# A change to a kernel

A Trainium2 kernel in Tile. Each change is traced through the code before it is run; then its result is given, and at the end why.

## The inputs

From the reference program:

~~~python
kernel_name = 'mk_prb_d1_jaxref_r8_c9dc63'
_drawn_inputs = setup_inputs
def setup_inputs(seed: int=0):
    np.random.seed(seed)
    _w = jnp.asarray
    def _L0_attn_setup():
        import jax, jax.numpy as jnp
        import numpy as np
        HEADS = 16
        SCALE = 8.0
        EPS = 1e-12
        def _l2norm(t):
            n = jnp.sqrt(jnp.sum(t * t, axis=-1, keepdims=True))
            return t / jnp.maximum(n, EPS)
        key = jax.random.key(seed)
        k0, k1, k2, k3, k4 = jax.random.split(key, 5)
        b, n, d = (1, 512, 128)
        w_scale = 1.0 / np.sqrt(d)
        return {'x': jax.random.normal(k0, (b, n, d), dtype=jnp.float32), 'Wq': jax.random.normal(k1, (d, d), dtype=jnp.float32) * w_scale, 'Wk': jax.random.normal(k2, (d, d), dtype=jnp.float32) * w_scale, 'Wv': jax.random.normal(k3, (d, d), dtype=jnp.float32) * w_scale, 'Wo': jax.random.normal(k4, (d, d), dtype=jnp.float32) * w_scale}
    _L0_attn_in = _L0_attn_setup()
    def _L0_ffn_setup():
        import jax, jax.numpy as jnp
        import numpy as np
        B, S, H, M, E, K = (4, 256, 128, 512, 8, 2)
        key = jax.random.key(seed)
        ks = jax.random.split(key, 6)
        x = jax.random.normal(ks[0], (B, S, H), dtype=jnp.float32)
        Wr = jax.random.normal(ks[1], (E, H), dtype=jnp.float32) * (1.0 / np.sqrt(H))
        W1 = jax.random.normal(ks[2], (E, M, H), dtype=jnp.float32) * np.sqrt(2.0 / (H + M))
        b1 = jax.random.normal(ks[3], (E, M), dtype=jnp.float32) * 1e-06
        W2 = jax.random.normal(ks[4], (E, H, M), dtype=jnp.float32) * np.sqrt(2.0 / (H + M))
        b2 = jax.random.normal(ks[5], (E, H), dtype=jnp.float32) * 1e-06
        return {'x': x, 'Wr': Wr, 'W1': W1, 'b1': b1, 'W2': W2, 'b2': b2}
    _L0_ffn_in = _L0_ffn_setup()
    _d = {'L0_attn_x': _L0_attn_in['x'], 'L0_attn_Wq': _L0_attn_in['Wq'], 'L0_attn_Wk': _L0_attn_in['Wk'], 'L0_attn_Wv': _L0_attn_in['Wv'], 'L0_attn_Wo': _L0_attn_in['Wo'], 'L0_ffn_Wr': _L0_ffn_in['Wr'], 'L0_ffn_W1': _L0_ffn_in['W1'], 'L0_ffn_b1': _L0_ffn_in['b1'], 'L0_ffn_W2': _L0_ffn_in['W2'], 'L0_ffn_b2': _L0_ffn_in['b2']}
    _x0 = _d['L0_attn_x']
    _d['L0_attn_x'] = jax.random.normal(jax.random.fold_in(jax.random.key(seed), 1), (16, 512, 128), dtype=_x0.dtype)
    del _x0
    return _d
def setup_inputs(seed=0):
    import zlib
    import numpy as np
    out = dict(_drawn_inputs(seed))
    spreads = {}
    factors = {}
    for name, (base, spread) in spreads.items():
        noise = np.random.default_rng([zlib.crc32(name.encode()), seed]).standard_normal(out[name].shape)
        drawn = base * np.exp(spread * noise) if base else spread * noise
        out[name] = jnp.asarray(drawn.astype(out[name].dtype))
    for name, factor in factors.items():
        out[name] = (out[name] * factor).astype(out[name].dtype)
    return out
~~~

## The kernel

This version passes the check below.

~~~python
from contextlib import ExitStack
import concourse.bass as bass
import concourse.tile as tile
from concourse import mybir
from concourse.bass import ts
from concourse.masks import make_identity
from concourse._compat import with_exitstack
F32 = mybir.dt.float32
AF = mybir.ActivationFunctionType
ALU = mybir.AluOpType
AX = mybir.AxisListType
PSUM = bass.MemoryType.PSUM
HEADS = 16
SCALE = 8.0
L2_EPS = 1e-12
LN_EPS = 1e-5
@with_exitstack
def attention_moe_kernel(
    ctx: ExitStack,
    tc: tile.TileContext,
    x: bass.AP,
    wq: bass.AP,
    wk: bass.AP,
    wv: bass.AP,
    wo: bass.AP,
    wrT: bass.AP,
    w1T: bass.AP,
    b1T: bass.AP,
    w2T: bass.AP,
    b2: bass.AP,
    out: bass.AP,
):
    nc = tc.nc
    B, S, D = x.shape
    E = wrT.shape[1]
    M = w1T.shape[2]
    P = 128
    NC = S // P
    NM = M // P
    DH = D // HEADS
    VW = 32
    NQKV = 3 * D + E
    NG = 4
    GB = 4
    LAG = 1
    const = ctx.enter_context(tc.tile_pool(name="const", bufs=1))
    keep = ctx.enter_context(tc.tile_pool(name="keep", bufs=1))
    x_sb = []
    def load_x(b):
        t = keep.tile([P, NC, D], F32, tag=f"x{b}", name=f"x{b}")
        nc.sync.dma_start(t, x[b].rearrange("(c p) d -> p c d", p=P))
        x_sb.append(t)
    wall = const.tile([P, NQKV], F32, name="wall")
    wo_sb = const.tile([P, D], F32, name="wo_sb")
    b2_sb = const.tile([E, D], F32, name="b2_sb")
    b1_sb = const.tile([P, E, NM], F32, name="b1_sb")
    w1_sb = const.tile([P, E, M], F32, name="w1_sb")
    w2_sb = const.tile([P, E, NM, D], F32, name="w2_sb")
    for n, w in enumerate((wq, wk, wv)):
        nc.scalar.dma_start(wall[:, n * D : (n + 1) * D], w)
    nc.scalar.dma_start(wall[:, 3 * D :], wrT)
    nc.scalar.dma_start(wo_sb, wo)
    nc.scalar.dma_start(b2_sb, b2)
    for b in range(B):
        load_x(b)
    nc.sync.dma_start(b1_sb, b1T)
    for e in range(E):
        nc.sync.dma_start(w1_sb[:, e], w1T[:, e])
        nc.sync.dma_start(w2_sb[:, e], w2T[:, e])
    ident = const.tile([P, P], F32, name="ident")
    make_identity(nc, ident)
    hm4 = const.tile([P, NG, P // (NG * DH)], F32, name="hm4")
    nc.gpsimd.memset(hm4, 1.0)
    for sign, base in ((1, 0), (-1, DH - 1)):
        nc.gpsimd.affine_select(
            out=hm4,
            in_=hm4,
            compare_op=ALU.is_ge,
            fill=0.0,
            base=base,
            pattern=[[-sign * DH, NG], [-sign * NG * DH, P // (NG * DH)]],
            channel_multiplier=sign,
        )
    hmask = const.tile([P, NG], F32, name="hmask")
    nc.vector.tensor_reduce(hmask, hm4, AX.X, ALU.add)
    tri = const.tile([P, E, E], F32, name="tri")
    nc.gpsimd.memset(tri, 1.0)
    nc.gpsimd.affine_select(
        out=tri,
        in_=tri,
        compare_op=ALU.is_gt,
        fill=0.0,
        base=0,
        pattern=[[1, E], [-1, E]],
        channel_multiplier=0,
    )
    xnT = [keep.tile([P, S], F32, tag=f"xnT{b}", name=f"xnT{b}") for b in range(B)]
    w_all = keep.tile([P, B, NC, E], F32, name="w_all")
    mv = keep.tile([P, B * NC, 2], F32, name="mv")
    rstd = keep.tile([P, B * NC], F32, name="rstd")
    with ExitStack() as actx:
        actx.enter_context(tc.manual_schedule(engines={mybir.EngineType.PE}))
        pool = lambda name, bufs, **kw: actx.enter_context(
            tc.tile_pool(name=name, bufs=bufs, **kw)
        )
        p2 = pool("p2", 2)
        sm = pool("sm", 2)
        exp_p = pool("exp_p", 5)
        ps_sim = pool("ps_sim", 3, space=PSUM)
        ps_av = pool("ps_av", 1, space=PSUM)
        ps_m = pool("ps_m", 1, space=PSUM)
        def misc(name):
            return ps_m.tile([P, 512], F32, tag="misc", name=name)
        def stats(b0):
            for b in range(b0, b0 + GB):
                st = sm.tile([P, NC, 6], F32, tag="st", name=f"st{b}")
                for c in range(NC):
                    nc.vector.bn_stats(st[:, c], x_sb[b][:, c])
                    nc.vector.bn_aggr(mv[:, b * NC + c], st[:, c])
            cols = slice(b0 * NC, (b0 + GB) * NC)
            sd = sm.tile([P, GB * NC], F32, tag="sd", name=f"sd{b0}")
            nc.vector.tensor_scalar_add(sd, mv[:, cols, 1], LN_EPS)
            nc.scalar.activation(sd, sd, AF.Sqrt)
            nc.vector.reciprocal(rstd[:, cols], sd)
        vaugs = [
            const.tile([P, NC, HEADS, VW], F32, tag=f"vaug{n}", name=f"vaug{n}")
            for n in range(2)
        ]
        for t in vaugs:
            nc.gpsimd.memset(t, 0.0)
            nc.gpsimd.memset(t[:, :, :, DH : DH + 1], 1.0)
        live = {}
        def prep(b):
            st = live[b] = {}
            qkv = p2.tile([P, NC, NQKV], F32, tag="qkv", name=f"qkv{b}")
            vaug = vaugs[b % 2]
            qkn = p2.tile([P, NC, 2 * D], F32, tag="qkn", name=f"qkn{b}")
            qT = p2.tile([P, S], F32, tag="qT", name=f"qT{b}")
            kT = p2.tile([P, NG, S], F32, tag="kT", name=f"kT{b}")
            st.update(vaug=vaug, qT=qT, kT=kT)
            def norm():
                if b % GB == 0:
                    stats(b)
                xn = p2.tile([P, NC, D], F32, tag="xn", name=f"xn{b}")
                for c in range(NC):
                    i = b * NC + c
                    nc.vector.tensor_scalar(
                        xn[:, c], x_sb[b][:, c], mv[:, i, 0:1], rstd[:, i : i + 1],
                        ALU.subtract, ALU.mult,
                    )
                st["xn"] = xn
            def tx():
                pt = misc(f"xnt{b}")
                for c in range(NC):
                    nc.tensor.transpose(pt[:, ts(c, P)], st["xn"][:, c], ident)
                nc.vector.tensor_copy(xnT[b], pt)
            def proj(c):
                pp = misc(f"proj{b}_{c}")
                nc.tensor.matmul(
                    pp[:, :NQKV], xnT[b][:, ts(c, P)], wall, start=True, stop=True
                )
                nc.scalar.copy(qkv[:, c], pp[:, :NQKV])
            def l2norm():
                nc.gpsimd.tensor_copy(
                    vaug[:, :, :, 0:DH],
                    qkv[:, :, 2 * D : 3 * D].rearrange("p c (h d) -> p c h d", d=DH),
                )
                nc.gpsimd.tensor_mul(qkn, qkv[:, :, : 2 * D], qkv[:, :, : 2 * D])
                ss = sm.tile([P, NC, 2 * HEADS], F32, tag="ss", name=f"ss{b}")
                nc.vector.tensor_reduce(
                    ss, qkn.rearrange("p c (h d) -> p c h d", d=DH), AX.X, ALU.add
                )
                nc.vector.tensor_scalar_max(ss, ss, L2_EPS * L2_EPS)
                nc.scalar.activation(ss, ss, AF.Sqrt)
                rn = sm.tile([P, NC, 2 * HEADS], F32, tag="rn", name=f"rn{b}")
                nc.vector.reciprocal(rn, ss)
                nc.vector.tensor_mul(
                    qkn.rearrange("p c (h d) -> p c h d", d=DH),
                    qkv[:, :, : 2 * D].rearrange("p c (h d) -> p c h d", d=DH),
                    rn.unsqueeze(3).to_broadcast([P, NC, 2 * HEADS, DH]),
                )
            def tq():
                pt = misc(f"qt{b}")
                for c in range(NC):
                    nc.tensor.transpose(pt[:, ts(c, P)], qkn[:, c, :D], ident)
                nc.vector.tensor_copy(qT, pt)
            def tk():
                pt = misc(f"kt{b}")
                for c in range(NC):
                    nc.tensor.transpose(pt[:, ts(c, P)], qkn[:, c, D:], ident)
                nc.vector.tensor_copy(kT[:, NG - 1], pt)
                for r in range(NG):
                    nc.vector.tensor_scalar_mul(
                        kT[:, r], kT[:, NG - 1], hmask[:, r : r + 1]
                    )
            def route():
                lg = qkv[:, :, 3 * D :]
                four = [P, NC, E, E]
                this = lg.unsqueeze(3).to_broadcast(four)
                other = lg.unsqueeze(2).to_broadcast(four)
                gt = sm.tile(four, F32, tag="gt", name=f"gt{b}")
                eq = sm.tile(four, F32, tag="eq", name=f"eq{b}")
                nc.vector.tensor_tensor(gt, other, this, ALU.is_gt)
                nc.vector.tensor_tensor(eq, other, this, ALU.is_equal)
                nc.vector.tensor_mul(eq, eq, tri.unsqueeze(1).to_broadcast(four))
                nc.vector.tensor_add(gt, gt, eq)
                three = [P, NC, E]
                rank = sm.tile(three, F32, tag="rank", name=f"rank{b}")
                nc.vector.tensor_reduce(rank, gt, AX.X, ALU.add)
                mx = sm.tile([P, NC], F32, tag="mx", name=f"mx{b}")
                nc.vector.tensor_reduce(mx, lg, AX.X, ALU.max)
                pr = sm.tile(three, F32, tag="pr", name=f"pr{b}")
                nc.vector.tensor_sub(pr, lg, mx.unsqueeze(2).to_broadcast(three))
                nc.scalar.activation(pr, pr, AF.Exp)
                sel = sm.tile(three, F32, tag="sel", name=f"sel{b}")
                nc.vector.tensor_single_scalar(sel, rank, 1.5, ALU.is_lt)
                for k in range(2):
                    sums = sm.tile([P, NC], F32, tag="sums", name=f"sums{b}_{k}")
                    nc.vector.tensor_reduce(sums, pr, AX.X, ALU.add)
                    nc.vector.reciprocal(sums, sums)
                    to = w_all[:, b] if k else pr
                    nc.vector.tensor_mul(
                        to, pr, sums.unsqueeze(2).to_broadcast(three)
                    )
                    if not k:
                        nc.vector.tensor_mul(pr, pr, sel)
            def tw():
                pt = misc(f"wt{b}")
                for c in range(NC):
                    nc.tensor.transpose(pt[:E, ts(c, P)], w_all[:, b, c], ident)
                wT = p2.tile([E, S], F32, tag="wT", name=f"wT{b}")
                nc.scalar.copy(wT, pt[:E])
                st["wT"] = wT
            return [norm, tx] + [lambda c=c: proj(c) for c in range(NC)] + [
                l2norm, route, gap, gap, gap, tq, tk, tw,
            ]
        def gap():
            pass
        def part(b, r, av):
            oa = p2.tile([P, S], F32, tag="oa", name=f"oa{b}_{r}")
            nc.vector.tensor_copy(oa, av)
            def back():
                pt = misc(f"back{b}_{r}")
                for c in range(NC):
                    nc.tensor.transpose(pt[:, ts(c, P)], oa[:, ts(c, P)], ident)
                sums = pt.rearrange("p (a v) -> p a v", v=VW)
                den = sm.tile([P, NC * NG], F32, tag="den", name=f"den{b}_{r}")
                nc.vector.reciprocal(den, sums[:, :, DH])
                o = live[b]["o"].rearrange("p c (g r d) -> p (c g) r d", r=NG, d=DH)
                nc.vector.tensor_mul(
                    o[:, :, r],
                    sums[:, :, 0:DH],
                    den.unsqueeze(2).to_broadcast([P, NC * NG, DH]),
                )
            return [gap, back]
        def finish(b):
            st = live[b]
            oT = p2.tile([P, S], F32, tag="oT", name=f"oT{b}")
            def to():
                pt = misc(f"ot{b}")
                for c in range(NC):
                    nc.tensor.transpose(pt[:, ts(c, P)], st["o"][:, c], ident)
                nc.scalar.copy(oT, pt)
            def wout():
                po = misc(f"po{b}")
                for c in range(NC):
                    nc.tensor.matmul(
                        po[:, ts(c, P)], oT[:, ts(c, P)], wo_sb, start=True, stop=False
                    )
                    nc.tensor.matmul(
                        po[:, ts(c, P)], st["wT"][:, ts(c, P)], b2_sb,
                        start=False, stop=True,
                    )
                xb = x_sb[b].rearrange("p c d -> p (c d)")
                nc.vector.tensor_add(xb, po, xb)
                del live[b]
            return [gap, to, gap, wout]
        stages = (((0, 0),), ((1, 0), (3, (NC - 1) * P)), ((2, 0),))
        def scores(b, r, stage):
            st = live[b]
            blocks = stages[stage]
            width = sum((NC - j) * P for j, _ in blocks)
            halves = [
                ps_sim.tile([P, 2, S], F32, tag="sim", name=f"sim{b}_{r}_{stage}_{n}")
                for n in range(2)
            ]
            for j, col in blocks:
                for g in range(NG):
                    rows = slice(32 * g, 32 * g + 32)
                    nc.tensor.matmul(
                        halves[g // 2][:, g % 2, col : col + (NC - j) * P],
                        st["kT"][rows, r, ts(j, P)],
                        st["qT"][rows, j * P :],
                        start=True,
                        stop=True,
                    )
            exps = []
            for n, half in enumerate(halves):
                ex = exp_p.tile([P, 2, S], F32, tag="ex", name=f"ex{b}_{r}_{stage}_{n}")
                nc.scalar.activation(
                    ex[:, :, :width], half[:, :, :width], AF.Exp, scale=SCALE
                )
                for _, col in blocks:
                    diag = ex[:, :, col : col + P]
                    nc.gpsimd.affine_select(
                        out=diag,
                        in_=diag,
                        compare_op=ALU.is_ge,
                        fill=0.0,
                        base=0,
                        pattern=[[0, 2], [1, P]],
                        channel_multiplier=-1,
                    )
                exps.append(ex)
            return exps
        def weigh(b, r, stage, ex, av):
            vaug = live[b]["vaug"]
            for j, col in stages[stage]:
                for g in range(NG):
                    nc.tensor.matmul(
                        av[32 * g : 32 * g + VW, j * P :],
                        vaug[:, j, NG * g + r],
                        ex[g // 2][:, g % 2, col : col + (NC - j) * P],
                        start=(j == 0),
                        stop=(j == 2),
                    )
        for step in prep(0):
            step()
        pending = []
        ends, steps = [], []
        def go():
            step = ends.pop(0) if ends else gap
            if step is gap and steps:
                step = steps.pop(0)
            step()
        def weigh_pending():
            b, r, stage, ex, av = pending.pop(0)
            weigh(b, r, stage, ex, av)
            if stage == len(stages) - 1:
                ends.extend(part(b, r, av) + (finish(b) if r == NG - 1 else []))
        for b in range(B):
            if b + 1 < B:
                steps += prep(b + 1)
            live[b]["o"] = p2.tile([P, NC, D], F32, tag="o", name=f"o{b}")
            for r in range(NG):
                av = None
                for stage in range(len(stages)):
                    if stage == 0:
                        av = ps_av.tile([P, S], F32, tag="av", name=f"av{b}_{r}")
                    ex = scores(b, r, stage)
                    go()
                    pending.append((b, r, stage, ex, av))
                    if len(pending) > LAG:
                        weigh_pending()
                    go()
            while steps:
                go()
        while pending:
            weigh_pending()
        while ends:
            go()
    with ExitStack() as fctx:
        pool = lambda name, bufs, **kw: fctx.enter_context(
            tc.tile_pool(name=name, bufs=bufs, **kw)
        )
        g_p = pool("g_p", 3)
        ps_h = pool("ps_h", 6, space=PSUM)
        ps_y = pool("ps_y", 2, space=PSUM)
        def hidden(b, e):
            gT = g_p.tile([P, NM, S], F32, tag="gT", name=f"gT{b}_{e}")
            for m in range(NM):
                ph = ps_h.tile([P, S], F32, tag="ph", name=f"ph{b}_{e}_{m}")
                nc.tensor.matmul(
                    ph, w1_sb[:, e, ts(m, P)], xnT[b], start=True, stop=True
                )
                nc.scalar.activation(
                    gT[:, m], ph, AF.Gelu, bias=b1_sb[:, e, m : m + 1]
                )
            return gT
        def mix(b, e, gT):
            py = ps_y.tile([P, NC, D], F32, tag="py", name=f"py{b}_{e}")
            for c in range(NC):
                for m in range(NM):
                    nc.tensor.matmul(
                        py[:, c], gT[:, m, ts(c, P)], w2_sb[:, e, m],
                        start=(m == 0), stop=(m == NM - 1),
                    )
            for c in range(NC):
                nc.vector.scalar_tensor_tensor(
                    x_sb[b][:, c], py[:, c], w_all[:, b, c, e : e + 1], x_sb[b][:, c],
                    ALU.mult, ALU.add,
                )
            if e == E - 1:
                nc.sync.dma_start(out[b].rearrange("(c p) d -> p c d", p=P), x_sb[b])
        ahead = None
        for b in range(B):
            for e in range(E):
                gT = hidden(b, e)
                if ahead is not None:
                    mix(*ahead)
                ahead = (b, e, gT)
        mix(*ahead)
def kernel(**inputs):
    import numpy as np
    import concourse.bacc as bacc
    from concourse.bass_utils import run_bass_kernel_spmd
    P = 128
    w1 = np.asarray(inputs["L0_ffn_W1"])
    w2 = np.asarray(inputs["L0_ffn_W2"])
    b1 = np.asarray(inputs["L0_ffn_b1"])
    E, M, D = w1.shape
    laid_out = {
        "x": inputs["L0_attn_x"],
        "wq": inputs["L0_attn_Wq"],
        "wk": inputs["L0_attn_Wk"],
        "wv": inputs["L0_attn_Wv"],
        "wo": inputs["L0_attn_Wo"],
        "wrT": np.asarray(inputs["L0_ffn_Wr"]).T,
        "w1T": w1.transpose(2, 0, 1),
        "b1T": b1.reshape(E, M // P, P).transpose(2, 0, 1),
        "w2T": w2.reshape(E, D, M // P, P).transpose(3, 0, 2, 1),
        "b2": inputs["L0_ffn_b2"],
    }
    nc = bacc.Bacc("TRN2", target_bir_lowering=False, num_devices=1)
    arrays, args = {}, []
    for name, a in laid_out.items():
        a = np.ascontiguousarray(a)
        arrays[f"in_{name}_dram"] = a
        args.append(
            nc.dram_tensor(
                f"in_{name}_dram", a.shape, mybir.dt.from_np(a.dtype), kind="ExternalInput"
            ).ap()
        )
    shape = np.asarray(inputs["L0_attn_x"]).shape
    args.append(nc.dram_tensor("out_0_dram", shape, F32, kind="ExternalOutput").ap())
    with tile.TileContext(nc) as tc:
        attention_moe_kernel(tc, *args)
    r = run_bass_kernel_spmd(nc, [arrays], core_ids=[0])
    return r.results[0]["out_0_dram"]
~~~

## The check

Each version is built for the chip and then run in the instruction-level simulator with its race detector on. The run must end, and the outputs must be finite and agree with the reference within bounds. A version can fail by a data race, a semaphore race, a deadlock, NaN or inf, wrong values, a read of memory that it has not written, or a refusal by the build. The simulator fills memory that was never written with NaN and refuses most reads of bytes that still belong to an earlier tile. Tile gives a tile its slot at its first write; tiles of one tag take their slots in the order in which the code first writes them, while other ready work may be reordered; a deadlock over slots is found when the kernel is built. The race detector takes semaphore waits and drains, with what follows from them, as order. Queue order serves between TensorE's matmuls and transposes, except in the row-tile case below; on another engine it does not order a compute instruction's write after an earlier compute instruction's read, whatever the distance. It also counts as data races, when nothing orders them, two engines on one PSUM bank and 32-partition quadrant, reads included; two matmuls from different row tiles of one tiling mode into one bank and quadrant; and two Pool instructions in which different Q7 cores both read or both write the same 16 partitions, the cores being counted from each operand's start partition. A wait on an engine's compute instruction covers its earlier compute instructions. Most reads of SBUF or PSUM bytes last written under another tensor's name are refused, padding included.

## Change 1, to the kernel above

~~~diff
--- before.py
+++ after.py
@@ -6,6 +6,7 @@
 from concourse.masks import make_identity
 from concourse._compat import with_exitstack
 F32 = mybir.dt.float32
+I32 = mybir.dt.int32
 AF = mybir.ActivationFunctionType
 ALU = mybir.AluOpType
 AX = mybir.AxisListType
@@ -39,10 +40,19 @@
     NM = M // P
     DH = D // HEADS
     VW = 32
-    NQKV = 3 * D + E
+    NQKV = 3 * D
     NG = 4
     GB = 4
     LAG = 1
+    T = B * S
+    NT = B * NC
+    BT = 2 * P
+    NB = 2 * T // BT + E - 1
+    NR = 3
+    NFILL = -(-NB * BT // (P * NR))
+    SLOTS = NFILL * P * NR
+    ROW = D + 2
+    FIRST = B - 3
     const = ctx.enter_context(tc.tile_pool(name="const", bufs=1))
     keep = ctx.enter_context(tc.tile_pool(name="keep", bufs=1))
     x_sb = []
@@ -51,22 +61,22 @@
         nc.sync.dma_start(t, x[b].rearrange("(c p) d -> p c d", p=P))
         x_sb.append(t)
     wall = const.tile([P, NQKV], F32, name="wall")
+    wr_sb = const.tile([P, 32], F32, name="wr_sb")
     wo_sb = const.tile([P, D], F32, name="wo_sb")
-    b2_sb = const.tile([E, D], F32, name="b2_sb")
     b1_sb = const.tile([P, E, NM], F32, name="b1_sb")
-    w1_sb = const.tile([P, E, M], F32, name="w1_sb")
-    w2_sb = const.tile([P, E, NM, D], F32, name="w2_sb")
+    nc.vector.memset(wr_sb, 0.0)
+    nc.scalar.dma_start(wr_sb[:, :E], wrT)
     for n, w in enumerate((wq, wk, wv)):
         nc.scalar.dma_start(wall[:, n * D : (n + 1) * D], w)
-    nc.scalar.dma_start(wall[:, 3 * D :], wrT)
     nc.scalar.dma_start(wo_sb, wo)
-    nc.scalar.dma_start(b2_sb, b2)
+    nc.scalar.dma_start(b1_sb, b1T)
     for b in range(B):
         load_x(b)
-    nc.sync.dma_start(b1_sb, b1T)
-    for e in range(E):
-        nc.sync.dma_start(w1_sb[:, e], w1T[:, e])
-        nc.sync.dma_start(w2_sb[:, e], w2T[:, e])
+    dram = ctx.enter_context(
+        tc.tile_pool(name="dram", bufs=1, space=bass.MemoryType.DRAM)
+    )
+    slots = dram.tile([SLOTS, ROW], F32, name="slots")
+    results = dram.tile([2 * T + 2 * P * NR, D], F32, name="results")
     ident = const.tile([P, P], F32, name="ident")
     make_identity(nc, ident)
     hm4 = const.tile([P, NG, P // (NG * DH)], F32, name="hm4")
@@ -95,11 +105,17 @@
         channel_multiplier=0,
     )
     xnT = [keep.tile([P, S], F32, tag=f"xnT{b}", name=f"xnT{b}") for b in range(B)]
-    w_all = keep.tile([P, B, NC, E], F32, name="w_all")
-    mv = keep.tile([P, B * NC, 2], F32, name="mv")
-    rstd = keep.tile([P, B * NC], F32, name="rstd")
+    wsel = keep.tile([P, 2, NT], F32, name="wsel")
+    pos = keep.tile([P, 2, NT], I32, name="pos")
+    bexp = keep.tile([P, NB], F32, name="bexp")
+    bexp_i = keep.tile([P, NB], I32, name="bexp_i")
+    bias1 = keep.tile([P, NB, NM], F32, name="bias1")
+    mv = keep.tile([P, NT, 2], F32, name="mv")
+    rstd = keep.tile([P, NT], F32, name="rstd")
     with ExitStack() as actx:
-        actx.enter_context(tc.manual_schedule(engines={mybir.EngineType.PE}))
+        actx.enter_context(
+            tc.manual_schedule(engines={mybir.EngineType.PE, mybir.EngineType.SP})
+        )
         pool = lambda name, bufs, **kw: actx.enter_context(
             tc.tile_pool(name=name, bufs=bufs, **kw)
         )
@@ -123,12 +139,172 @@
             nc.scalar.activation(sd, sd, AF.Sqrt)
             nc.vector.reciprocal(rstd[:, cols], sd)
         vaugs = [
-            const.tile([P, NC, HEADS, VW], F32, tag=f"vaug{n}", name=f"vaug{n}")
+            p2.tile([P, NC, HEADS, VW], F32, tag=f"vaug{n}", name=f"vaug{n}", bufs=1)
             for n in range(2)
         ]
-        for t in vaugs:
-            nc.gpsimd.memset(t, 0.0)
-            nc.gpsimd.memset(t[:, :, :, DH : DH + 1], 1.0)
+        def normalise(b):
+            if b % GB == 0:
+                stats(b)
+            for c in range(NC):
+                i = b * NC + c
+                nc.gpsimd.tensor_scalar(
+                    rows[:, i, :D], x_sb[b][:, c], mv[:, i, 0:1], rstd[:, i : i + 1],
+                    ALU.subtract, ALU.mult,
+                )
+            half = ps_sim.tile([P, 2, S], F32, tag="sim", name=f"xnt{b}")
+            for c in range(NC):
+                nc.tensor.transpose(half[:, 0, ts(c, P)], rows[:, b * NC + c, :D], ident)
+            nc.scalar.copy(xnT[b], half[:, 0])
+        def route(b0):
+            n = GB * NC
+            cols = slice(b0 * NC, b0 * NC + n)
+            lt = misc(f"lt{b0}")
+            for g in range(GB):
+                nc.tensor.matmul(
+                    lt[32 * g : 32 * g + 32], wr_sb, xnT[b0 + g], start=True, stop=True
+                )
+            ltT = p2.tile([P, S], F32, tag="oa", name=f"ltT{b0}")
+            nc.vector.tensor_copy(ltT, lt)
+            half = ps_sim.tile([P, 2, S], F32, tag="sim", name=f"lg{b0}")
+            for c in range(NC):
+                nc.tensor.transpose(half[:, 0, ts(c, P)], ltT[:, ts(c, P)], ident)
+            three = [P, n, E]
+            def new(name, shape=three):
+                return rs.tile(shape, F32, tag=name, name=f"{name}{b0}")
+            lg, val, pr = new("lg"), new("val"), new("pr")
+            nc.vector.tensor_copy(
+                lg.rearrange("p (g c) e -> p c g e", g=GB),
+                half[:, 0].rearrange("p (c g w) -> p c g w", g=GB, w=32)[:, :, :, :E],
+            )
+            wide = lambda t: t.unsqueeze(2).to_broadcast(three)
+            tops, seen = [], lg
+            for k in range(2):
+                mx, at = new(f"mx{k}", [P, n]), new(f"at{k}", [P, n])
+                sel = sels[k][:, cols]
+                nc.vector.tensor_reduce(mx, seen, AX.X, ALU.max)
+                nc.vector.tensor_tensor(val, seen, wide(mx), ALU.is_equal)
+                nc.vector.tensor_mul(val, val, back_e.unsqueeze(1).to_broadcast(three))
+                nc.vector.tensor_reduce(at, val, AX.X, ALU.max)
+                nc.vector.tensor_tensor(sel, val, wide(at), ALU.is_equal)
+                if not k:
+                    nc.vector.tensor_scalar(
+                        rows[:, cols, D + 1], at, -1.0, float(E), ALU.mult, ALU.add
+                    )
+                    rest = new("rest")
+                    nc.vector.scalar_tensor_tensor(
+                        rest, sel, -3.0e38, lg, ALU.mult, ALU.add
+                    )
+                    seen = rest
+                tops.append(mx)
+            nc.vector.tensor_sub(pr, lg, wide(tops[0]))
+            nc.scalar.activation(pr, pr, AF.Exp)
+            two = new("two", [P, 2, n])
+            for k in range(2):
+                nc.vector.tensor_sub(two[:, k], tops[k], tops[0])
+            nc.scalar.activation(two, two, AF.Exp)
+            sums = new("sums", [P, n])
+            nc.vector.tensor_reduce(sums, pr, AX.X, ALU.add)
+            nc.vector.reciprocal(sums, sums)
+            nc.vector.tensor_mul(
+                two, two, sums.unsqueeze(1).to_broadcast([P, 2, n])
+            )
+            nc.vector.tensor_add(sums, two[:, 0], two[:, 1])
+            nc.vector.reciprocal(sums, sums)
+            nc.vector.tensor_mul(
+                wsel[:, :, cols], two, sums.unsqueeze(1).to_broadcast([P, 2, n])
+            )
+        def place():
+            def wide(name, n=NT):
+                t = exp_p.tile([P, 2, S], F32, tag="ex", name=name)
+                return t.rearrange("p a s -> p (a s)")[:, : n * E].rearrange(
+                    "p (n e) -> p n e", e=E
+                )
+            both = wide("both")
+            nc.vector.tensor_add(both, sels[0], sels[1])
+            half = ps_sim.tile([P, 2, S], F32, tag="sim", name="before")
+            before, count = half[:, 0].rearrange("p (n e) -> p n e", e=E), half[:, 1]
+            for e in range(E):
+                nc.tensor.matmul(
+                    count[:NT, e : e + 1], both[:, :, e], ones[:, 0:1],
+                    start=True, stop=True,
+                )
+            cnt = rs.tile([NT, E], F32, tag="cnt", name="cnt")
+            nc.vector.tensor_copy(cnt, count[:NT, :E])
+            early = wide("early")[:NT]
+            nc.vector.tensor_mul(
+                early,
+                cnt.unsqueeze(1).to_broadcast([NT, NT, E]),
+                upper[:NT, :NT].unsqueeze(2).to_broadcast([NT, NT, E]),
+            )
+            nc.tensor.matmul(before, upper, both, start=True, stop=False)
+            nc.tensor.matmul(before, ones[:NT], early, start=False, stop=True)
+            total = misc("total")
+            nc.tensor.matmul(total[:, :E], ones[:NT], cnt, start=True, stop=True)
+            many = T // BT
+            more = rs.tile([P, E, many], F32, tag="more", name="more")
+            nblk = rs.tile([P, E], F32, tag="nblk", name="nblk")
+            start = rs.tile([P, E], F32, tag="start", name="start")
+            end = rs.tile([P, E], F32, tag="end", name="end")
+            tot = rs.tile([P, E], F32, tag="tot", name="tot")
+            nc.vector.tensor_copy(tot, total[:, :E])
+            nc.vector.tensor_tensor(
+                more,
+                tot.unsqueeze(2).to_broadcast([P, E, many]),
+                steps_bt.unsqueeze(1).to_broadcast([P, E, many]),
+                ALU.is_gt,
+            )
+            nc.vector.tensor_reduce(nblk, more, AX.X, ALU.add)
+            sq = rs.tile([P, E, E], F32, tag="sq", name="sq")
+            nc.vector.tensor_mul(
+                sq, tri, nblk.unsqueeze(1).to_broadcast([P, E, E])
+            )
+            nc.vector.tensor_reduce(start, sq, AX.X, ALU.add)
+            nc.vector.tensor_add(end, start, nblk)
+            nc.vector.tensor_single_scalar(start, start, float(BT), ALU.mult)
+            slot = wide("slot")
+            nc.vector.tensor_add(
+                slot, before, start.unsqueeze(1).to_broadcast([P, NT, E])
+            )
+            for k in range(2):
+                mine = wide(f"mine{k}")
+                at = rs.tile([P, NT], F32, tag="slot_k", name=f"slot_k{k}")
+                nc.vector.tensor_mul(mine, slot, sels[k])
+                nc.vector.tensor_reduce(at, mine, AX.X, ALU.add)
+                nc.vector.tensor_copy(pos[:, k], at)
+            past = wide("past", NB)
+            nc.vector.tensor_tensor(
+                past,
+                iota_b.unsqueeze(2).to_broadcast([P, NB, E]),
+                end.unsqueeze(1).to_broadcast([P, NB, E]),
+                ALU.is_ge,
+            )
+            nc.vector.tensor_reduce(bexp, past, AX.X, ALU.add)
+            nc.vector.tensor_scalar_min(bexp, bexp, float(E - 1))
+            nc.vector.tensor_copy(bexp_i, bexp)
+            nc.vector.tensor_tensor(
+                past,
+                bexp.unsqueeze(2).to_broadcast([P, NB, E]),
+                iota_b[:, :E].unsqueeze(1).to_broadcast([P, NB, E]),
+                ALU.is_equal,
+            )
+            for m in range(NM):
+                part_m = wide(f"part_m{m}", NB)
+                nc.vector.tensor_mul(
+                    part_m, past, b1_sb[:, :, m].unsqueeze(1).to_broadcast([P, NB, E])
+                )
+                nc.vector.tensor_reduce(bias1[:, :, m], part_m, AX.X, ALU.add)
+        sent = []
+        def send(k, i):
+            sent.append(nc.gpsimd.indirect_dma_start(
+                slots[:, :],
+                bass.IndirectOffsetOnAxis(ap=pos[:, k, i : i + 1], axis=0),
+                rows[:, i],
+                None,
+            ))
+            apart(sent[-1], "sent")
+        def apart(ins, group):
+            tc.declare_no_dep(ins.ins, group=group, reason="rows of their own")
+            tc.add_to_no_dep_group(group, ins.ins)
         live = {}
         def prep(b):
             st = live[b] = {}
@@ -138,22 +314,6 @@
             qT = p2.tile([P, S], F32, tag="qT", name=f"qT{b}")
             kT = p2.tile([P, NG, S], F32, tag="kT", name=f"kT{b}")
             st.update(vaug=vaug, qT=qT, kT=kT)
-            def norm():
-                if b % GB == 0:
-                    stats(b)
-                xn = p2.tile([P, NC, D], F32, tag="xn", name=f"xn{b}")
-                for c in range(NC):
-                    i = b * NC + c
-                    nc.vector.tensor_scalar(
-                        xn[:, c], x_sb[b][:, c], mv[:, i, 0:1], rstd[:, i : i + 1],
-                        ALU.subtract, ALU.mult,
-                    )
-                st["xn"] = xn
-            def tx():
-                pt = misc(f"xnt{b}")
-                for c in range(NC):
-                    nc.tensor.transpose(pt[:, ts(c, P)], st["xn"][:, c], ident)
-                nc.vector.tensor_copy(xnT[b], pt)
             def proj(c):
                 pp = misc(f"proj{b}_{c}")
                 nc.tensor.matmul(
@@ -193,46 +353,8 @@
                     nc.vector.tensor_scalar_mul(
                         kT[:, r], kT[:, NG - 1], hmask[:, r : r + 1]
                     )
-            def route():
-                lg = qkv[:, :, 3 * D :]
-                four = [P, NC, E, E]
-                this = lg.unsqueeze(3).to_broadcast(four)
-                other = lg.unsqueeze(2).to_broadcast(four)
-                gt = sm.tile(four, F32, tag="gt", name=f"gt{b}")
-                eq = sm.tile(four, F32, tag="eq", name=f"eq{b}")
-                nc.vector.tensor_tensor(gt, other, this, ALU.is_gt)
-                nc.vector.tensor_tensor(eq, other, this, ALU.is_equal)
-                nc.vector.tensor_mul(eq, eq, tri.unsqueeze(1).to_broadcast(four))
-                nc.vector.tensor_add(gt, gt, eq)
-                three = [P, NC, E]
-                rank = sm.tile(three, F32, tag="rank", name=f"rank{b}")
-                nc.vector.tensor_reduce(rank, gt, AX.X, ALU.add)
-                mx = sm.tile([P, NC], F32, tag="mx", name=f"mx{b}")
-                nc.vector.tensor_reduce(mx, lg, AX.X, ALU.max)
-                pr = sm.tile(three, F32, tag="pr", name=f"pr{b}")
-                nc.vector.tensor_sub(pr, lg, mx.unsqueeze(2).to_broadcast(three))
-                nc.scalar.activation(pr, pr, AF.Exp)
-                sel = sm.tile(three, F32, tag="sel", name=f"sel{b}")
-                nc.vector.tensor_single_scalar(sel, rank, 1.5, ALU.is_lt)
-                for k in range(2):
-                    sums = sm.tile([P, NC], F32, tag="sums", name=f"sums{b}_{k}")
-                    nc.vector.tensor_reduce(sums, pr, AX.X, ALU.add)
-                    nc.vector.reciprocal(sums, sums)
-                    to = w_all[:, b] if k else pr
-                    nc.vector.tensor_mul(
-                        to, pr, sums.unsqueeze(2).to_broadcast(three)
-                    )
-                    if not k:
-                        nc.vector.tensor_mul(pr, pr, sel)
-            def tw():
-                pt = misc(f"wt{b}")
-                for c in range(NC):
-                    nc.tensor.transpose(pt[:E, ts(c, P)], w_all[:, b, c], ident)
-                wT = p2.tile([E, S], F32, tag="wT", name=f"wT{b}")
-                nc.scalar.copy(wT, pt[:E])
-                st["wT"] = wT
-            return [norm, tx] + [lambda c=c: proj(c) for c in range(NC)] + [
-                l2norm, route, gap, gap, gap, tq, tk, tw,
+            return [lambda c=c: proj(c) for c in range(NC)] + [
+                l2norm, gap, gap, gap, gap, tq, tk,
             ]
         def gap():
             pass
@@ -265,16 +387,12 @@
                 po = misc(f"po{b}")
                 for c in range(NC):
                     nc.tensor.matmul(
-                        po[:, ts(c, P)], oT[:, ts(c, P)], wo_sb, start=True, stop=False
-                    )
-                    nc.tensor.matmul(
-                        po[:, ts(c, P)], st["wT"][:, ts(c, P)], b2_sb,
-                        start=False, stop=True,
+                        po[:, ts(c, P)], oT[:, ts(c, P)], wo_sb, start=True, stop=True
                     )
                 xb = x_sb[b].rearrange("p c d -> p (c d)")
                 nc.vector.tensor_add(xb, po, xb)
                 del live[b]
-            return [gap, to, gap, wout]
+            return [gap, to, gap, wout] + ([lambda: combine(b)] if b >= FIRST else [])
         stages = (((0, 0),), ((1, 0), (3, (NC - 1) * P)), ((2, 0),))
         def scores(b, r, stage):
             st = live[b]
@@ -324,11 +442,57 @@
                         start=(j == 0),
                         stop=(j == 2),
                     )
+        rctx = ExitStack()
+        rs = rctx.enter_context(tc.tile_pool(name="rs", bufs=1))
+        rows = rs.tile([P, NT, ROW], F32, name="rows")
+        sels = [
+            rs.tile([P, NT, E], F32, tag=f"sel{k}", name=f"sel{k}") for k in range(2)
+        ]
+        ones = rs.tile([P, P], F32, name="ones")
+        nc.gpsimd.memset(ones, 1.0)
+        upper = rs.tile([P, P], F32, name="upper")
+        nc.gpsimd.affine_select(
+            out=upper, in_=ones, compare_op=ALU.is_gt, fill=0.0, base=0,
+            pattern=[[1, P]], channel_multiplier=-1,
+        )
+        count_up = rs.tile([P, NB], I32, name="count_up")
+        iota_b = rs.tile([P, NB], F32, name="iota_b")
+        steps_bt = rs.tile([P, T // BT], F32, name="steps_bt")
+        back_e = rs.tile([P, E], F32, name="back_e")
+        fill = rs.tile([P, NR, ROW], F32, name="fill")
+        def counting(out, n, first, step, per_partition):
+            nc.gpsimd.iota(
+                count_up[:, :n], pattern=[[step, n]], base=first,
+                channel_multiplier=per_partition,
+            )
+            nc.vector.tensor_copy(out, count_up[:, :n])
+        nc.gpsimd.memset(fill, 0.0)
+        counting(fill[:, :, D], NR, 2 * T, 2, 2 * NR)
+        for k in range(NFILL):
+            nc.scalar.dma_start(
+                slots[k * P * NR : (k + 1) * P * NR].rearrange("(p r) w -> p r w", r=NR),
+                fill,
+            )
+        counting(rows[:, :, D], NT, 0, 2 * P, 2)
+        counting(iota_b, NB, 0, 1, 0)
+        counting(steps_bt, T // BT, 0, BT, 0)
+        counting(back_e, E, E, -1, 0)
+        for t in vaugs:
+            nc.gpsimd.memset(t, 0.0)
+            nc.gpsimd.memset(t[:, :, :, DH : DH + 1], 1.0)
+        for b in range(B):
+            normalise(b)
+            if b % GB == GB - 1:
+                route(b - GB + 1)
+        place()
+        sends = [lambda k=k, i=i: send(k, i) for i in range(NT) for k in range(2)]
         for step in prep(0):
             step()
         pending = []
         ends, steps = [], []
         def go():
+            if sends:
+                sends.pop(0)()
             step = ends.pop(0) if ends else gap
             if step is gap and steps:
                 step = steps.pop(0)
@@ -338,9 +502,128 @@
             weigh(b, r, stage, ex, av)
             if stage == len(stages) - 1:
                 ends.extend(part(b, r, av) + (finish(b) if r == NG - 1 else []))
+        def open_experts():
+            for name, bufs in (("w_p", 3), ("g_p", 2), ("y_p", 3)):
+                ep[name] = actx.enter_context(tc.tile_pool(name=name, bufs=bufs))
+        ep = {}
+        def fetch(i):
+            e = nc.sync.value_load(bexp_i[0:1, i : i + 1], min_val=0, max_val=E - 1)
+            xg = ep["w_p"].tile([P, 2, ROW], F32, tag="xg", name=f"xg{i}")
+            w1 = ep["w_p"].tile([P, M], F32, tag="w1", name=f"w1_{i}")
+            w2 = ep["w_p"].tile([P, NM, D], F32, tag="w2", name=f"w2_{i}")
+            bb = ep["w_p"].tile([P, D], F32, tag="bb", name=f"bb{i}")
+            nc.sync.dma_start(
+                xg, slots[i * BT : (i + 1) * BT].rearrange("(c p) w -> p c w", p=P)
+            )
+            nc.sync.dma_start(w1, w1T[:, bass.ds(e, 1)].rearrange("p a m -> p (a m)"))
+            nc.sync.dma_start(
+                w2, w2T[:, bass.ds(e, 1)].rearrange("p a m d -> p (a m) d")
+            )
+            nc.sync.dma_start(bb, b2[bass.ds(e, 1)].to_broadcast([P, D]))
+            return xg, w1, w2, bb
+        def turn(i, got):
+            xg = got[0]
+            pt = misc(f"xgt{i}")
+            for c in range(2):
+                nc.tensor.transpose(pt[:, ts(c, P)], xg[:, c, :D], ident)
+            xgT = ep["g_p"].tile([P, BT], F32, tag="xgT", name=f"xgT{i}")
+            nc.vector.tensor_copy(xgT, pt[:, :BT])
+            return xgT
+        def hidden(i, got, xgT):
+            half = ps_sim.tile([P, 2, S], F32, tag="sim", name=f"ph{i}")
+            ph = half.rearrange("p a (b s) -> p (a b) s", s=BT)
+            gT = ep["g_p"].tile([P, NM, BT], F32, tag="gT", name=f"gT{i}")
+            for m in range(NM):
+                nc.tensor.matmul(
+                    ph[:, m], got[1][:, ts(m, P)], xgT, start=True, stop=True
+                )
+                nc.scalar.activation(
+                    gT[:, m], ph[:, m], AF.Gelu, bias=bias1[:, i, m : m + 1]
+                )
+            return gT
+        def mix(i, got, gT):
+            xg, _, w2, bb = got
+            to = ep["y_p"].tile([P, 2], I32, tag="to", name=f"to{i}")
+            nc.vector.scalar_tensor_tensor(
+                to, xg[:, :, D + 1], bexp[:, i : i + 1], xg[:, :, D],
+                ALU.not_equal, ALU.add,
+            )
+            av = ps_av.tile([P, S], F32, tag="av", name=f"py{i}")
+            py = av.rearrange("p (c d) -> p c d", d=D)
+            for c in range(2):
+                for m in range(NM):
+                    nc.tensor.matmul(
+                        py[:, c], gT[:, m, ts(c, P)], w2[:, m],
+                        start=(m == 0), stop=(m == NM - 1),
+                    )
+            y = ep["y_p"].tile([P, 2, D], F32, tag="y", name=f"y{i}")
+            nc.vector.tensor_add(
+                y, py[:, :2], bb.unsqueeze(1).to_broadcast([P, 2, D])
+            )
+            for c in range(2):
+                apart(
+                    nc.gpsimd.indirect_dma_start(
+                        results[:, :],
+                        bass.IndirectOffsetOnAxis(ap=to[:, c : c + 1], axis=0),
+                        y[:, c],
+                        None,
+                    ),
+                    "results",
+                )
+        def experts():
+            got = {0: fetch(0)}
+            xgT = {0: turn(0, got[0])}
+            ahead = None
+            for i in range(NB):
+                if i + 1 < NB:
+                    got[i + 1] = fetch(i + 1)
+                gT = hidden(i, got[i], xgT.pop(i))
+                if i + 1 < NB:
+                    xgT[i + 1] = turn(i + 1, got[i + 1])
+                if ahead is not None:
+                    mix(*ahead)
+                ahead = (i, got.pop(i), gT)
+            mix(*ahead)
+        back_in = {}
+        def bring(b):
+            yt = ep["g_p"].tile([P, NC, 2, D], F32, tag="yt", name=f"yt{b}")
+            nc.sync.dma_start(
+                yt,
+                results[2 * S * b : 2 * S * (b + 1)].rearrange(
+                    "(c p k) d -> p c k d", p=P, k=2
+                ),
+            )
+            back_in[b] = yt
+        def combine(b):
+            if not back_in:
+                bring(b)
+            if b + 1 < B:
+                bring(b + 1)
+            yt = back_in.pop(b)
+            for c in range(NC):
+                i = b * NC + c
+                for k in range(2):
+                    nc.vector.scalar_tensor_tensor(
+                        x_sb[b][:, c], yt[:, c, k], wsel[:, k, i : i + 1], x_sb[b][:, c],
+                        ALU.mult, ALU.add,
+                    )
+            nc.sync.dma_start(out[b].rearrange("(c p) d -> p c d", p=P), x_sb[b])
+        def flush():
+            while pending:
+                weigh_pending()
+            while ends or steps:
+                go()
         for b in range(B):
             if b + 1 < B:
                 steps += prep(b + 1)
+            if b == FIRST:
+                flush()
+                while sends:
+                    go()
+                rctx.close()
+                open_experts()
+                experts()
+                late = [lambda n=n: combine(n) for n in range(FIRST)]
             live[b]["o"] = p2.tile([P, NC, D], F32, tag="o", name=f"o{b}")
             for r in range(NG):
                 av = None
@@ -353,53 +636,13 @@
                     if len(pending) > LAG:
                         weigh_pending()
                     go()
+                    if b >= FIRST and late:
+                        late.pop(0)()
             while steps:
                 go()
-        while pending:
-            weigh_pending()
-        while ends:
-            go()
-    with ExitStack() as fctx:
-        pool = lambda name, bufs, **kw: fctx.enter_context(
-            tc.tile_pool(name=name, bufs=bufs, **kw)
-        )
-        g_p = pool("g_p", 3)
-        ps_h = pool("ps_h", 6, space=PSUM)
-        ps_y = pool("ps_y", 2, space=PSUM)
-        def hidden(b, e):
-            gT = g_p.tile([P, NM, S], F32, tag="gT", name=f"gT{b}_{e}")
-            for m in range(NM):
-                ph = ps_h.tile([P, S], F32, tag="ph", name=f"ph{b}_{e}_{m}")
-                nc.tensor.matmul(
-                    ph, w1_sb[:, e, ts(m, P)], xnT[b], start=True, stop=True
-                )
-                nc.scalar.activation(
-                    gT[:, m], ph, AF.Gelu, bias=b1_sb[:, e, m : m + 1]
-                )
-            return gT
-        def mix(b, e, gT):
-            py = ps_y.tile([P, NC, D], F32, tag="py", name=f"py{b}_{e}")
-            for c in range(NC):
-                for m in range(NM):
-                    nc.tensor.matmul(
-                        py[:, c], gT[:, m, ts(c, P)], w2_sb[:, e, m],
-                        start=(m == 0), stop=(m == NM - 1),
-                    )
-            for c in range(NC):
-                nc.vector.scalar_tensor_tensor(
-                    x_sb[b][:, c], py[:, c], w_all[:, b, c, e : e + 1], x_sb[b][:, c],
-                    ALU.mult, ALU.add,
-                )
-            if e == E - 1:
-                nc.sync.dma_start(out[b].rearrange("(c p) d -> p c d", p=P), x_sb[b])
-        ahead = None
-        for b in range(B):
-            for e in range(E):
-                gT = hidden(b, e)
-                if ahead is not None:
-                    mix(*ahead)
-                ahead = (b, e, gT)
-        mix(*ahead)
+        flush()
+        while late:
+            late.pop(0)()
 def kernel(**inputs):
     import numpy as np
     import concourse.bacc as bacc
~~~

### Trace

1. Hunks in diff order.
- Constants: T=8192, NT=64, BT=256, NB=71, NFILL=48, SLOTS=18432, ROW=130, FIRST=13, NQKV=384.
- Weights: `wr_sb` [128,32] added; `w1_sb`, `w2_sb`, `b2_sb` removed; DRAM tiles `slots` [18432,130] and `results` [17152,128].
- Keep tiles `wsel`, `pos`, `bexp`, `bexp_i`, `bias1`; SP joins `manual_schedule`.
- `vaugs` move to p2 with bufs=1; new `normalise`, `route`, `place`, `send`, `apart` (tags sim, misc, oa, ex, pool rs).
- `norm`, `tx`, the old `route`, `tw` and the b2 matmul are removed; `finish` appends `combine` for b>=13.
- Pool `rs`, the fill of `slots`, iota tables, one send per `go`.
- `fetch`/`turn`/`hidden`/`mix`/`bring`/`combine` in pools w_p, g_p, y_p, with PSUM tags misc, sim, av; the dense FFN is removed.

2. Does SBUF fit? Bytes per partition:
- const: 1536+128+512+128+512+64+32+256 = 3168.
- keep: x 32768, xnT 32768, wsel 512, pos 512, bexp 2×288, bias1 1152, mv 512, rstd 256 = 69056.
- p2: vaug 2×8192, qkv 12288, qkn 8192, qT 4096, kT 16384, oa/oT/o 12288 = 69632.
- sm about 3400; exp_p 20480.
- rs: rows 33280, sels 4096, ones/upper 1024, fill 1568, more 1024, four [P,16,8] tiles 2048, small tiles about 2000 = about 45040.

The total is about 210,800. The Trainium skill's "SBUF — State Buffer" puts the usable space near 208 KiB, 212,992 bytes. The margin is about 2.2 KB, so it fits. After `rctx.close()` the expert pools take w_p 3×(1056+2048+2048+512)=16992, g_p 2×(1024+4096+4096)=18432 and y_p 3×1056=3168, together 38592, less than rs. PSUM is still 6+1+1 = 8 banks.

3. Are the writes present before the reads?
- `wr_sb` is memset, then columns 0:8 are loaded.
- `rows` columns 0:128 come from `normalise`, column 128 from `counting`, column 129 from `route` at k=0. All 64 chunks are covered before the first send.
- `fill` is memset whole, and 48×384 rows cover `slots`.
- Every token has two slots, so `results` rows 0..16383 are all scattered, and `bring` reads only those.

4. Is the routing right? The four `lt` matmuls are column tiles on disjoint quadrants of one bank. After the transposes, column c·128+32g+w holds the logit of batch b0+g, chunk c, expert w, which matches `lg` index g·4+c. `back_e` is 8..1, so `at` picks the lowest tied expert, and column 129 = 8−at is its index. `wsel` is the softmax of the top two, renormalised, as in the old code.

5. PSUM groups in `place`: `count` lies in bank 1 of `half`, `before` in bank 0. The eight `start=True` count matmuls clear bits only and nothing accumulates there. `before` opens with `start=True` and adds 64 contraction rows from row 0. `upper[k,m]` = (m>k) gives earlier partitions in a chunk; `early` gives earlier chunks. Correct.

6. Tag `ex` (5 slots): both, early, slot, mine0, mine1 fill it. `past` needs a release of `both`, whose last reader is the first `before` matmul, which needs no later tile. Each `part_m` takes a freed slot while `past` stays live. No cycle forms.

7. Index bounds: at most 64+7 = 71 blocks, so the largest slot is 18175 < 18432. Padding ids are 16384+2r+6p; a padding row at block row c·128+p has distinct ids within one DMA, since 128 consecutive rows of a 384-row period do not repeat. The largest target is 17151, the last row of `results`. For real tokens `to` = 2t + (first expert ≠ block expert), unique overall.

8. Do padding rows collide between DMAs? A slot row's id depends only on row mod 384. Trailing blocks are whole padding with `bexp` = 7, so `to` = id+1. Block 70 covers rows 17920..18175; block 67 covers 17152..17407, and 17920−17152 = 768 = 2·384. Two such blocks, or partly filled blocks of experts 1..7, scatter to the same `results` rows. With roughly 68 blocks in use, block 68 c=0 (rows 17408.., residue 128) and block 69 c=1 (rows 17792.., residue 128) both write the same 128 rows. `apart(..., "results")` removes the tracked edge among these scatters. What remains is indirect: `to` and `y` have 3 slots, so mix(i+3) writes wait for the scatters of mix(i). Blocks i and i+1 have no such wait, and the pair i c=0, i+1 c=1 is exactly 384 rows apart. Likewise i c=1 and i+2 c=0 (256·2−128 = 384). A collision needs padding at the same p in both. Block 70 is padding unless the count reaches 71, and the last block of expert 7 has a padded tail. With n used blocks (about 68, at most 71), for n ≤ 69 blocks 69 c=1 and 68 c=0's tail or 70 c=1 and 69 c=0 are both padding: 69 c=0 starts at 17664 (residue 0), 70 c=1 at 18048 (residue 0). Both write rows 16385+2j with nothing ordering them. The Trainium skill's "DMA: Bandwidth & Descriptors" warns that two DMAs on one queue are not ordered; only the completion semaphore orders them. This is a write-write race in DRAM for all but extreme routing counts.

9. Could another wait order those two scatters? Between mix(69) and mix(70), Pool issues only scatters. Scatter 70 waits on DVE for `y70`, whose slot waited for scatters of block 67. `py70` waits on the DVE read of `py69`, not on a scatter of block 69. No path runs from the completion of scatter 69, so the race stands.

10. Earlier candidates.
- `sent`: real slots are unique, and the edges to the fill DMAs and to `fetch` remain tracked as printed.
- `hidden`: `ph[:,0]` and `ph[:,1]` share a bank; Tile serialises ScalarE against TensorE inside one tile.
- `normalise` on Pool reads `x_sb`, `mv`, `rstd` from partition 0, each core on its own partitions; operands are all SBUF.
- Builder acceptance of `value_load`, `bass.ds` and the strided offset AP `to[:, c:c+1]`: the Trainium skill does not say.

11. `combine` order: `late` runs 0..11 during b=13, and combine(12) at b=14's first stage. `flush` finished `wout` for batches up to 12 beforehand. combine(13) is queued after `wout(13)`, about ten `go` calls later, so `back_in[13]` exists. An empty `back_in` occurs only at b=0. The `yt` tag holds 2 slots with at most two live. Sends: 128, with 24 `go` calls per batch, are finished long before b=13.

12. Weighing. Space, slots, PSUM flags and values close. The first fault met is the pair of unordered scatters to shared dump rows of `results`, which depends only on the number of trailing padding blocks. A build refusal of a new instruction would come earlier but no printed line shows one. The forecast is a data race.

Verdict before the run: it fails with a data race (chance of passing: 30 in 100).

### Result

The version failed with a data race.

~~~text
RaceCondition: Single-core race (core 0)
WRITE(results_107) without proper synchronization with prior op WRITE(results_107) that updates DMASW0_49 to 544, but this WRITE only waited on DMASW0_49 >= 528. Both are SDMA packets (numbered per (queue, engine) ring, over the whole run, in the order their producers registered them): prior is packet #264 on SWDGE queue 0 (qPoolDynamic) engine 0; current is packet #267 on SWDGE queue 0 (qPoolDynamic) engine 0: same ring (engine 0), but no packet from #264 up to (not including) #267 carries DMB or WB, and a bit on the later packet itself orders nothing before it. Remedy: DMB or WB on the earli [cut]
Prior Instruction I-9159 :  PL DMACopy wait:S[DVE_49]>=795 out=[dt.float32@results_107_set:[[128, 17152], [1, 128]]] in=[dt.float32@y68_9155_set:[[256, 128], [1, 128]], dt.int32@to68_9144_set:[[2, 128], [1, 1]], R[Pool_last_index_9157]] queue=qPoolDynamic mode=Copy oob_is_err=True cce_op=AluOpType.bypass single_packet=False ant_dge_precooked=False  update:S[DMASW0_49]+=16
Current Instruction I-9191 :  PL DMACopy wait:S[DMASW3_49]>=528 out=[dt.float32@results_107_set:[[128, 17152], [1, 128]]] in=[dt.float32@y69_9184_set+128:[[256, 128], [1, 128]], dt.int32@to69_9173_set+1:[[2, 128], [1, 1]], R[Pool_last_index_9189]] queue=qPoolDynamic mode=Copy oob_is_err=True cce_op=AluOpType.bypass single_packet=False ant_dge_precooked=False  update:S[DMASW3_49]+=16
~~~

## Trying a fix

Step 8 found it: prior I-9159 is block 68's c=0 scatter (`y68`), current I-9191 block 69's c=1 scatter (`y69`, +128), both on dump residue 128 of `results_107`. The prior updates DMASW0_49 to 544; the current waited only for 528. Three blocks need separate ids.

~~~diff
--- before.py
+++ after.py
@@ -49,5 +49,5 @@
     BT = 2 * P
     NB = 2 * T // BT + E - 1
-    NR = 3
+    NR = 6
     NFILL = -(-NB * BT // (P * NR))
     SLOTS = NFILL * P * NR
~~~

The padding ids now repeat every 768 rows, exactly three blocks, so blocks i to i+2 share none. Block i+3 reuses them, but its `to` and `y` wait for block i's scatters through three `y_p` slots. `NFILL` becomes 24, `SLOTS` stays 18432, and `results` has 17920 rows with 17919 the largest target. `fill` grows by about 1.6 KB per partition, within the 2.2 KB margin. A hidden fault in `combine` remains the main risk. Chance of passing: 77 in 100.

The patched version passed the check.

The run confirms that a period of 768 rows leaves no race on `results` and that the larger `fill` fits; it was not run on a chip. The patch cures the fault and gives up no overlap, only about 1.6 KB of SBUF per partition and 768 more rows of `results`. "2.2 KB margin" is too low: about 3.3 KB were free. `NR = 6` fits three `y_p` slots; raising the `bufs` of `y_p` would need a larger `NR`.

## Why change 1 failed

The deciding rule is in the Trainium skill's "DMA: Bandwidth & Descriptors": one queue does not order the writes of two DMAs; a wait on the first one's completion semaphore does. Before the change the dense FFN added into `x_sb` with tracked vector instructions, and nothing scattered to DRAM.

`apart` now rests on the reuse distance of the padding ids. Only the checker objects to the version that failed: `bring` reads rows below 16384, so the contested rows are never read.

The trace in hindsight. Step 8 decided it, naming the reported pair.

False steps:
- Step 2, "sm about 3400": st, sd, ss, rn and den total 2496, so the sum is about 209,700 and the margin about 3.3 KB.
- Step 11, "about ten `go` calls later": combine(13) comes six calls after combine(12).
- Step 12, "depends only on the number of trailing padding blocks": with 70 blocks used, it also depends on the padding in the used blocks, such as that in block 69 c=0.

Step 8's "roughly 68 blocks" was a guess; the message shows padding in block 68 c=0. Reaching the simulator settles space and step 10's builder doubts. The patched version passed, so the check met no second fault.

To carry over. Where indirect scatters are declared independent of each other, compute the target rows of padding entries as well as real ones, and compare their repeat period with how many scatters the source tile slots allow in flight.
